# A change to a kernel

A Trainium2 kernel in raw Bass. Each change is traced through the code before it is run; then its result is given, and at the end why.

## The inputs

From the reference program:

~~~python
kernel_name = 'mk_gnn_ffn_d1_gnn_r32_45f451'
~~~

The reference program's inputs, by name, type and shape:

~~~text
x: float32 [3125, 256]
src: int32 [50000]
dst: int32 [50000]
edge_weight: float32 [50000]
L0_gnn_W1: float32 [256, 256]
L0_gnn_b1: float32 [256]
L0_gnn_W2: float32 [256, 256]
L0_gnn_b2: float32 [256]
L0_gnn_eps: float32 [1]
L0_gnn_offset: float32 [256]
L0_gnn_scale: float32 [256]
L0_ffn_Wr: float32 [256, 8]
L0_ffn_br: float32 [8]
L0_ffn_ln_g: float32 [8, 256]
L0_ffn_ln_b: float32 [8, 256]
L0_ffn_W1: float32 [8, 256, 1024]
L0_ffn_b1: float32 [8, 1024]
L0_ffn_W2: float32 [8, 1024, 256]
L0_ffn_b2: float32 [8, 256]
~~~

## The kernel

This version passes the check below. Parts that the changes do not touch are left out, as marked.

~~~python
from contextlib import ExitStack
import numpy as np
import concourse.bass as bass
from concourse import mybir
ALU = mybir.AluOpType
ACT = mybir.ActivationFunctionType
AX_X = mybir.AxisListType.X
F32 = mybir.dt.float32
F16 = mybir.dt.float16
BF16 = mybir.dt.bfloat16
I32 = mybir.dt.int32
U32 = mybir.dt.uint32
P = 128
def moe_gnn_program(nc, x, src, dst, edge_weight, gW1, gb1, gW2, gb2, geps, goffset, gscale,
                    Wr, br, ln_g, ln_b, W1, b1, W2, b2, sum_d):
    N, D = x.shape
    E = src.shape[0]
    NE, _, H = W1.shape
    KC, HC = D // P, H // P
    NT = (N + P - 1) // P
    LAST = N - (NT - 1) * P
    NB = NT
    EC = (E + P - 1) // P
    EFULL = E // P
    EREST = E - EFULL * P
    CH = (79, 104, 104, EC - 287)
    NCH = len(CH)
    T0 = [sum(CH[:c]) for c in range(NCH)]
    SN = [-(-(C + NB - 1) // 4) * 4 for C in CH]
    SB = [sum(SN[:c]) for c in range(NCH)]
    STEPS = sum(SN)
    CMAX = max(CH) + max(CH) % 2
    assert max(SN) <= P
    RG = 20
    RING = 32
# ... lines 36 to 46 stand in the diff
    RC = KTOP * NT
    FT = (N * KTOP + NE * (P - 1)) // P
    XR = 4
    FT += -FT % XR
    WSCALE = 32.0
    WE = 2 * KC * H
    assert WE == 2 * HC * D
    PREP2 = 3
    LATE = (4, 5, 6, 7, 3)
    G = 5
# ... lines 57 to 60 left out
    with ExitStack() as ctx:
        def sb(name, shape, dt):
            return ctx.enter_context(nc.sbuf_tensor(name, shape, dt))
        def sem(name):
            return ctx.enter_context(nc.semaphore(name))
        bank = [ctx.enter_context(nc.psum_tensor(f"bank{i}", [P, 512], F32)) for i in range(8)]
        Wall = sb("Wall", [P, 2 * NE * WE], F16)
        RA = sb("RA", [P, (NT + 1) * D], F32)
        RB = sb("RB", [P, NT * D], F32)
        gbuf = sb("gbuf", [P, 8, D], F32)
        stage = sb("stage", [P, KC * H], F32)
        W2BASE = NE * WE
        def f32view(t, at, n):
            return t[:, 2 * at:2 * (at + n)].bitcast(F32)
        def w2_part(e, a, part):
            pieces = Wall[:, W2BASE + e * WE + a * 2 * H:W2BASE + e * WE + (a + 1) * 2 * H]
            return pieces.rearrange("p (c two d) -> p c two d", two=2, d=D)[:, :, part, :]
        w2f = W2BASE // 2
        x_in = f32view(Wall, w2f, NT * D).rearrange("p (t d) -> p t d", d=D)
        x_parts = f32view(Wall, w2f + NT * D, NT * D).bitcast(F16).rearrange("p (t d) -> p t d", d=2 * D)
# ... lines 81 to 84 left out
        at = w2f + PREP2 * WE // 2
# ... lines 86 to 91 left out
        at = 0
        e_oh = []
# ... lines 94 to 105 stand in the diff
        at += EC * PAY
        lo_hot = f32view(Wall, at, SR * P // 2).bitcast(F16).rearrange("p (s n) -> p s n", s=SR)
        at += SR * P // 2
        lo_word = f32view(Wall, at, SR * 2 * P).rearrange("p (s k n) -> p s k n", s=SR, k=2)
        at += SR * 2 * P
        hi16 = f32view(Wall, at, SR * P // 2).bitcast(F16).rearrange("p (s n) -> p s n", s=SR)
        at += SR * P // 2
        pos_f = f32view(Wall, at, P)
        pos_i, pos_j = (f32view(Wall, at + k * P, P).bitcast(I32) for k in range(1, 3))
        at += 3 * P
        blk_h = f32view(Wall, at, (EC + 1) // 2).bitcast(F16)[:, 0:EC]
        at += (EC + 1) // 2
        blk_i = f32view(Wall, at, EC).bitcast(I32)
        at += EC
        off_zero = f32view(Wall, at, EC)
        at += EC
        w_s = f32view(Wall, at, EC)
# ... lines 123 to 126 left out
        sel = f32view(Wall, at, P).bitcast(F16)[0:NB, :]
# ... lines 128 to 136 stand in the diff
        rank_s, first_n, last_n, pairs_n, some_n, ends_n, starts_n, delta_n, shift_n, down_n = (
# ... lines 138 to 147 left out
        rec_i = rec_all[:, 0:EC].bitcast(I32)
        rec_key, rec_w, rec_r = (rec_all[:, EC + k * STEPS:EC + (k + 1) * STEPS] for k in range(3))
        at = EC + 3 * STEPS
        at += at % 2
        above_big = rec_all[:, at:at + P // 2].bitcast(BF16)
# ... lines 153 to 162 stand in the diff
        for q in range(2):
            for lst, n in ((xhi, D // 2), (xlo, D // 2), (hhi, H // 2), (hlo, H // 2)):
                lst.append(RA[:, at:at + n].bitcast(F16))
                at += n
            h32.append(RA[:, at:at + H])
            at += H
# ... lines 169 to 176 stand in the diff
        above = sb("above", [P, P], F32)
# ... lines 178 to 180 left out
        iota_h = sb("iota_h", [P, 256], F16)
# ... lines 182 to 186 left out
        w_scale = sb("w_scale", [P, 1], F32)
# ... lines 188 to 191 left out
        biasT = sb("biasT", [P, P], F32)
# ... lines 193 to 204 left out
        rstd = sb("rstd", [P, NT], F32)
        nmr = sb("nmr", [P, NT], F32)
        mean1 = sb("mean1", [P, NT], F32)
        warm = sb("warm", [P, 1], F32)
        ends = sb("ends", [P, 1], F32)
        stats = small[:, 0:NT * 6].rearrange("p (t s) -> p t s", s=6)
        at = NT * 6
        cnt, cprev, first = (small[:, at + 32 * k:at + 32 * (k + 1)] for k in range(3))
# ... lines 213 to 218 left out
        e_key, e_idx = (stage[:, (k + 1) * 400:(k + 1) * 400 + EC].bitcast(I32) for k in range(2))
        ew = stage[:, 1200:1200 + EC]
# ... lines 221 to 251 left out
        spread_built = sem("spread_built")
# ... lines 253 to 265 stand in the diff
        idx_back = sem("idx_back")
        idx_mm = sem("idx_mm")
# ... lines 268 to 277 left out
        const_done = sem("const_done")
        dve_step = sem("dve_step")
        act_step = sem("act_step")
        pool_step = sem("pool_step")
        xl_scaled = sem("xl_scaled")
        xl_done = sem("xl_done")
# ... lines 284 to 294 left out
        payload_set = sem("payload_set")
# ... lines 296 to 299 left out
        recs_taken = sem("recs_taken")
        gathered = [sem(f"gathered{j}") for j in range(RING)]
# ... lines 302 to 308 stand in the diff
        mlp_in = sem("mlp_in")
# ... lines 310 to 345 left out
        block = ctx.enter_context(nc.Block())
        FULL = (NT - 1) * P
        STORES = 16 * 2 * (NT // G + 1)
        def groups(c):
            return (CH[c] + RG - 1) // RG
# ... lines 351 to 369 stand in the diff
            sp.wait_ge(const_done, 1)
            for a, t in ((src, e_key), (dst, e_idx), (edge_weight, ew)):
                sp.dma_start(t[:, 0:EFULL], a[0:EFULL * P].rearrange("(p c) -> p c", c=EFULL)).then_inc(edges_in, 16)
            for a, t in ((src, e_key), (dst, e_idx), (edge_weight, ew)):
                sp.dma_start(t[0:EREST, EFULL:EC], a[EFULL * P:E].rearrange("(p c) -> p c", c=1)).then_inc(edges_in, 16)
            sp.wait_ge(const_done, 2)
# ... lines 376 to 408 left out
            sp.dma_start(x1[:, 0:XEARLY, :], x[0:XEARLY * P, :].rearrange("(t p) d -> p t d", p=P)).then_inc(x_early, 16)
            sp.wait_ge(b2_ready, 1)
            sp.dma_start(biasrow_d[:, 0:NE * D].rearrange("k (p c) -> p k c", p=P), b2parts[:, :, 0:BC - KC]).then_inc(b2_in, 16)
            sp.dma_start(biasrow_d[:, NE * D:].rearrange("k (p c) -> p k c", p=P), b2parts[:, :, BC - KC:BC]).then_inc(b2_in, 16)
            sp.wait_ge(b2_in, 64)
# ... lines 414 to 439 stand in the diff
                    full = G - 1 if last else G
# ... lines 441 to 450 left out
        def _(pool):
            steps = [0]
            def link(ins):
                steps[0] += 1
                ins.then_inc(pool_step, 1)
                pool.wait_ge(pool_step, steps[0])
# ... lines 457 to 485 left out
            pool.nop().then_inc(const_done, 1)
            link(pool.iota(iota_i[:, 0:NT], [[1, NT]], base=0, channel_multiplier=0))
# ... lines 488 to 497 stand in the diff
                pool.tensor_tensor(acc[:, rows, :], x_in[:, rows, :],
                                   eps1[:, 0:1].rearrange("p (a b) -> p a b", a=1).to_broadcast([P, G, D]), ALU.mult).then_inc(acc_set, 1)
            pool.wait_ge(acc_set, NT // G)
            pool.wait_ge(xl_stored, 16 * (NT // G + 1))
            for c in range(NCH):
                pool.wait_ge(recs_taken, c + 1)
                for t in range(T0[c], T0[c] + CH[c]):
                    if t >= RING:
                        of = max(k for k in range(NCH) if T0[k] <= t - RING)
# ... lines 507 to 549 left out
        def _(pe):
# ... lines 551 to 558 left out
            def column_counts(c, k):
                pe.wait_ge(oh_built, sum(groups(j) for j in range(c)) + k + 1)
                for t in group_cols(c, k):
                    m = mm(ranks[0:NB, t:t + 1], e_oh[c % 2][:, t, :], one_h[:, 0:1], start=True, stop=True)
                m.then_inc(col_counts, 1)
# ... lines 564 to 574 left out
            def places(c, k):
                n = sum(groups(j) for j in range(c)) + k
                cols = group_cols(c, k)
                w = len(cols) * NB
                pe.wait_ge(spread_built, n + 1)
                if n >= 2:
# ... lines 581 to 600 stand in the diff
                pe.wait_ge(words_built, n + 1)
# ... lines 602 to 626 left out
            def agg_step(c, i):
# ... lines 628 to 632 left out
                if i < CH[c]:
                    t = T0[c] + i
                    pe.wait_ge(gathered[t % RING], 16 * (t // RING + 1))
                o = bank[1 + n % 3][:, 0:D]
                mm(o, Sw[:, n % SWR, 0, :], ring[:, bass.ds(at, D)], start=True, stop=False)
                mm(o, Sw[:, n % SWR, 1, :], ring[:, bass.ds(at, D)], start=False, stop=False)
# ... lines 639 to 651 stand in the diff
                column_counts(0, k)
            starts_of_blocks(0)
            pe.wait_ge(w_peak, 1)
            mm(misc[0:1, 0:P], w_max[:, 0:1], ident[:, :], start=True, stop=True).then_inc(w_rows, 1)
            ends_of_pairs(0)
# ... lines 657 to 662 stand in the diff
            pe.wait_ge(scale_ready, 1)
# ... lines 664 to 670 stand in the diff
            for c in range(NCH):
                k = 0
                for i in range(SN[c]):
                    agg_step(c, i)
                    if c + 1 < NCH:
# ... lines 676 to 679 left out
                            turn_indices(c + 1)
# ... lines 681 to 687 stand in the diff
            pe.wait_ge(mlp_in, 80)
# ... lines 689 to 808 left out
        def _(act):
            act.nop().then_inc(gelu_done, 4)
# ... lines 811 to 826 stand in the diff
            act.wait_ge(act_step, 1)
            act.activation(eps1[:, :], eps1[:, :], ACT.Copy, scale=w_scale[:, 0:1]).then_inc(eps_ready, 1)
            def words(n):
# ... lines 830 to 834 left out
            def sw_low(n):
                act.wait_ge(sw_hi, n + 1)
# ... lines 837 to 843 stand in the diff
                sw_low(n)
            for c in range(NCH - 1):
                k = 0
                for i in range(SN[c]):
                    while k < CH[c + 1] and sort_tick(c, k) <= i:
                        words(T0[c + 1] + k)
# ... lines 850 to 861 stand in the diff
                if SB[-1] + i + LEAD < STEPS:
                    sw_low(SB[-1] + i + LEAD)
                if i in CONV_AT:
                    e, k, a = CONV[CONV_AT[i]]
                    if k == 0:
                        w1_high(e, a, CONV_LOAD[e, k])
# ... lines 868 to 874 stand in the diff
                if 0 <= t < NT:
# ... lines 876 to 878 left out
                    act.activation(aggT[t % 2], bank[t % 2][:, 0:D], ACT.Copy, scale=w_back[:, 0:1]).then_inc(t_out, 1)
# ... lines 880 to 946 left out
        def _(dve):
            steps = [0]
            def link(ins):
                steps[0] += 1
                ins.then_inc(dve_step, 1)
                dve.wait_ge(dve_step, steps[0])
# ... lines 953 to 961 left out
            def column_hots(c, k):
                cols = group_cols(c, k)
                n, c0 = len(cols), T0[c] + k * RG
                dve.tensor_tensor(e_oh[c % 2][:, cols[0]:cols[-1] + 1, :],
                                  blk_h[:, c0:c0 + n].rearrange("p (t a) -> p t a", a=1).to_broadcast([P, n, NB]),
                                  iota_h[:, 0:NB].rearrange("p (a b) -> p a b", a=1).to_broadcast([P, n, NB]),
                                  ALU.is_equal).then_inc(oh_built, 1)
# ... lines 969 to 989 left out
            def codes(c):
                C, S = CH[c], SN[c]
                dve.wait_ge(pair_ends, c + 1)
                link(dve.tensor_copy(ends_n, ranks[0:NB, 164:165]))
                link(dve.tensor_tensor(starts_n, ends_n, pairs_n, ALU.subtract))
# ... lines 995 to 1023 stand in the diff
                dve.nop().then_inc(steps_ready, 1)
            def spread(c, k):
                cols = group_cols(c, k)
                n, w = sum(groups(j) for j in range(c)) + k, len(cols)
# ... lines 1028 to 1035 stand in the diff
                n, w = sum(groups(j) for j in range(c)) + k, len(cols)
                dve.wait_ge(place_mm, n + 1)
                dve.tensor_reduce(pos_f[:, cols[0]:cols[-1] + 1], bank[4 + n % 2][:, 0:w * NB].rearrange("p (t b) -> p t b", b=NB),
                                  AX_X, ALU.max).then_inc(place_taken, 1)
            def lanes(c):
                C, c0 = CH[c], T0[c]
                dve.wait_ge(place_taken, sum(groups(j) for j in range(c + 1)))
                link(dve.tensor_scalar(pos_i[:, 0:C], pos_f[:, 0:C], -BIG, None, ALU.add))
                link(dve.tensor_scalar(pos_j[:, 0:C], pos_i[:, 0:C], P - 1, None, ALU.bitwise_and))
                link(dve.tensor_copy(epay[:, c0:c0 + C, 0], pos_j[:, 0:C]))
                link(dve.tensor_scalar(pos_j[:, 0:C], pos_i[:, 0:C], 7, P - 1, ALU.arith_shift_right, ALU.bitwise_and))
                link(dve.tensor_scalar(pos_i[:, 0:C], pos_i[:, 0:C], SHIFT, None, ALU.arith_shift_right))
# ... lines 1048 to 1055 stand in the diff
                    bases(c)
                if i == at["codes"]:
# ... lines 1058 to 1067 stand in the diff
                m0, v0, m1, v1 = (stats[:, lo:hi, k] for k in (1, 2, 4, 5))
# ... lines 1069 to 1079 left out
            def coefficients(nth, lo, hi):
                dve.wait_ge(root_done, nth)
                refine(rstd[:, lo:hi], lnt[:, 2, lo:hi], lnt[:, 1, lo:hi])
                link(dve.scalar_tensor_tensor(out=nmr[:, lo:hi], in0=lnt[:, 0, lo:hi], scalar=-0.5, in1=rstd[:, lo:hi],
# ... lines 1084 to 1104 stand in the diff
            link(dve.tensor_scalar(w_exp[:, 1:2], w_exp[:, 0:1], -1.0, 268.0, ALU.mult, ALU.add))
            link(dve.tensor_scalar(w_scale[:, :].bitcast(I32), w_exp[:, 1:2], 23, None, ALU.logical_shift_left))
# ... lines 1107 to 1126 stand in the diff
                    dve.bn_stats(stats[:, t, :], x_in[:, t, :]).then_inc(stats_done, 1)
                dve.wait_ge(stats_done, hi)
# ... lines 1129 to 1139 stand in the diff
                    dve.wait_ge(sort_mm, n - SR + 1)
                dve.tensor_scalar(lo_hot[:, s, :], iota_h[:, 0:P], epay[:, n, 0:1], None, ALU.is_equal).then_inc(hot_built, 1)
                dve.tensor_scalar(hi16[:, s, 0:SN[c]], iota_h[:, 0:SN[c]], epay[:, n, 1:2], None, ALU.is_equal).then_inc(sort_built, 1)
            def records(c):
                S, at = SN[c], slice(SB[c], SB[c] + SN[c])
                dve.wait_ge(sort_mm, T0[c] + CH[c])
                node, high, index, low = (bank[0][:, j * P:j * P + S] for j in range(PAY))
                if c:
                    dve.wait_ge(idx_turned, c)
                dve.tensor_copy(idx_s[:, 0:S], index)
                dve.tensor_copy(rec_w[:, at], high)
                dve.tensor_copy(rec_key[:, at], node)
                link(dve.tensor_copy(pos_f[:, 0:S], low))
                dve.nop().then_inc(idx_out, 1)
                link(dve.scalar_tensor_tensor(out=rec_r[:, at], in0=rec_w[:, at], scalar=0.0, in1=rec_w[:, at],
                                              op0=ALU.is_equal, op1=ALU.add))
                link(dve.reciprocal(rec_r[:, at], rec_r[:, at]))
                link(dve.tensor_tensor(rec_r[:, at], rec_r[:, at], pos_f[:, 0:S], ALU.mult))
            def indices_back(c):
                dve.wait_ge(idx_turned, c + 1)
                dve.wait_ge(steps_ready, c + 1)
                link(dve.tensor_copy(idx_t[0:SN[c], :], bank[7][0:SN[c], 0:P]))
                dve.nop().then_inc(idx_back, 1)
            def indices(c):
                C, c0 = CH[c], T0[c]
                dve.wait_ge(idx_mm, c + 1)
                link(dve.tensor_scalar(pos_f[:, 0:C], bank[7][:, P:P + C], 0.0, -float(P), ALU.is_gt, ALU.mult))
# ... lines 1167 to 1217 stand in the diff
                sw_high(n)
            for c in range(NCH):
# ... lines 1220 to 1226 stand in the diff
                            k += 1
                        if i == records_tick(c):
                            records(c + 1)
                        if i == records_tick(c) + 2:
# ... lines 1231 to 1245 stand in the diff
                    for part in range(3):
# ... lines 1247 to 1249 left out
                    dve.nop().then_inc(b2_ready, 1)
# ... lines 1251 to 1427 left out
def kernel(**inputs):
# ... lines 1429 to 1433 left out
    for name, a in inputs.items():
        a = np.ascontiguousarray(a)
        arrays[f"in_{name}"] = a
        args.append(nc.dram_tensor(f"in_{name}", a.shape, mybir.dt.from_np(a.dtype), kind="ExternalInput").ap())
# ... lines 1438 to 1441 left out
~~~

## The check

Each version is built for the chip and then run in the instruction-level simulator with its race detector on. The run must end, and the outputs must be finite and agree with the reference within bounds. A version can fail by a data race, a semaphore race, a deadlock, NaN or inf, wrong values, a read of memory that it has not written, or a refusal by the build. The simulator fills memory that was never written with NaN and refuses most reads of bytes that still belong to an earlier tile.

## Change 1, to the kernel above

~~~diff
--- before.py
+++ after.py
@@ -36,11 +36,13 @@
     LEAD = 6
     SWR = 8
     LAG = 4
+    XL_AT = 14
     SR = 8
     PACK = 4
     KOFF = (NT // 2 + 1) * P
     BIG = float(1 << 20)
     SHIFT = 14
+    LOW = 11
     XSCALE = 1024.0
     KTOP = 2
     LN_EPS, GNN_EPS = 1e-5, 1e-10
@@ -94,12 +96,19 @@
         for k in range(2):
             e_oh.append(f32view(Wall, at, CMAX * NB // 2).bitcast(F16).rearrange("p (t b) -> p t b", b=NB))
             at += CMAX * NB // 2
+        N2 = 32 + NB
         spread_d = []
         for k in range(3):
-            spread_d.append(f32view(Wall, at, RG * NB)[0:NB, :].rearrange("p (t b) -> p t b", b=NB))
-            at += RG * NB
+            spread_d.append(f32view(Wall, at, RG * NB // 2).bitcast(F16)[0:N2, :].rearrange("p (t b) -> p t b", b=NB))
+            at += RG * NB // 2
         incl, base = (f32view(Wall, at + k * P, P)[0:NB, :] for k in range(2))
-        at += 2 * P
+        base_i, high_i = (f32view(Wall, at + k * P, P).bitcast(I32)[0:NB, :] for k in range(2, 4))
+        at += 4 * P
+        base_h = f32view(Wall, at, P // 2).bitcast(F16)[0:N2, :]
+        at += P // 2
+        unit_h = f32view(Wall, at, P // 2).bitcast(F16)[0:N2, :]
+        own_h = f32view(Wall, at + P // 2, P // 2).bitcast(F16)[0:N2, 0:NB]
+        at += P
         PAY = 4
         epay = f32view(Wall, at, EC * PAY).rearrange("p (c k) -> p c k", k=PAY)
         e16 = f32view(Wall, at, EC * PAY).bitcast(F16).rearrange("p (c k two) -> p c k two", k=PAY, two=2)
@@ -128,9 +137,9 @@
         at += P
         after = f32view(Wall, at, P).bitcast(F16)[0:NB, :]
         at += P
-        row_b, row_t = (f32view(Wall, at + k * P, P)[0:1, :] for k in range(2))
-        row_i = f32view(Wall, at + 2 * P, P)[0:1, :].bitcast(I32)
-        at += 3 * P
+        row_t = f32view(Wall, at, P)[0:1, :]
+        row_i = f32view(Wall, at + P, P)[0:1, :].bitcast(I32)
+        at += 2 * P
         small25 = f32view(Wall, at, 64)[0:NB, :]
         at += 64
         assert at <= w2f
@@ -153,10 +162,10 @@
         iota_k = rec_all[:, at + P // 2:at + P].bitcast(F16)
         assert at + P <= 8 * D
         SWF = SWR * 2 * P // 2
-        TABF = STEPS // PACK
-        XEARLY = (NT * D - SWF - 2 * TABF) // D
+        TABF = STEPS + STEPS // PACK
+        XEARLY = (NT * D - SWF - TABF) // D
         Sw = RB[:, NT * D - SWF:NT * D].bitcast(F16).rearrange("p (s k n) -> p s k n", s=SWR, k=2)
-        blk_tab, slot_tab = (RB[0:1, NT * D - SWF - k * TABF:NT * D - SWF - (k - 1) * TABF].bitcast(I32) for k in (1, 2))
+        blk_tab, slot_tab = (RB[0:1, NT * D - SWF - lo:NT * D - SWF - hi].bitcast(I32) for lo, hi in ((STEPS, 0), (TABF, STEPS)))
         xs = [RA[:, q * D:(q + 1) * D] for q in range(XR)]
         at = XR * D
         xhi, xlo, hhi, hlo, h32, ysb = [], [], [], [], [], []
@@ -169,8 +178,9 @@
             ysb.append(RA[:, at:at + D])
             at += D
         assert at <= NT * D
-        def w2_staged(a):
-            return stage[:, a * H:(a + 1) * H].rearrange("p (c d) -> p c d", d=D)
+        stages = [stage[:, :], f32view(Wall, (NE - 1) * WE // 2, KC * H)]
+        def w2_staged(a, load=0):
+            return stages[load % 2][:, a * H:(a + 1) * H].rearrange("p (c d) -> p c d", d=D)
         aggT, h1T, xT = ([rec_all[:, (2 * k + q) * D:(2 * k + q + 1) * D] for q in range(2)] for k in range(3))
         ident = sb("ident", [P, P], F32)
         ones = sb("ones", [P, P], F32)
@@ -253,13 +263,13 @@
         place_mm = sem("place_mm")
         place_taken = sem("place_taken")
         eps_in = sem("eps_in")
-        x_read = sem("x_read")
         w_peak = sem("w_peak")
         w_rows = sem("w_rows")
         w_tops = sem("w_tops")
         scale_ready = sem("scale_ready")
         scale_mm = sem("scale_mm")
         hi_rows = sem("hi_rows")
+        xl_rows = sem("xl_rows")
         sw_hi = sem("sw_hi")
         idx_out = sem("idx_out")
         idx_turned = sem("idx_turned")
@@ -302,7 +312,7 @@
         sw_built = sem("sw_built")
         agg_mm = sem("agg_mm")
         agg_added = sem("agg_added")
-        staged = sem("staged")
+        staged = [sem(f"staged{k}") for k in range(2)]
         w_hi = sem("w_hi")
         w_done = sem("w_done")
         b1_mm = sem("b1_mm")
@@ -351,19 +361,28 @@
         def group_cols(c, k):
             return range(k * RG, min((k + 1) * RG, CH[c]))
         def sort_tick(c, k):
-            return 1 + k * (CH[c] - 14) // CH[c + 1]
+            return 1 + k * (CH[c] - 22) // CH[c + 1]
         def records_tick(c):
             return sort_tick(c, CH[c + 1] - 1) + LAG + 2
         def rank_ticks(c):
-            n = groups(c)
-            return dict(total=n + 2, start=n + 4, base=n + 6, ends=n + 8, codes=n + 10, row=n + 12, table=n + 14,
-                        spread=n + 11, place=n + 13, take=n + 14, words=2 * n + 15)
+            n, whole = groups(c), CH[c - 2] if c > 1 else CH[0] - SR + 5
+            at = dict(total=3 * n + 2, start=3 * n + 4, base=3 * n + 6, ends=3 * n + 9, codes=3 * n + 12, row=3 * n + 15,
+                      spread=3 * n + 16, place=3 * n + 18, table=3 * n + 20, take=3 * n + 23)
+            every = (whole - 6 - at["take"]) // n
+            at.update(every=every, words=at["take"] + every * (n - 1) + 2)
+            assert at["words"] <= whole - 3
+            return at
+        def part_of(i, first, every, n):
+            k, off = divmod(i - first, every)
+            return k if off == 0 and 0 <= k < n else None
         CONV = [(e, k, a) for e in range(NE) for k in range(2 if e < PREP2 else 1) for a in range(2)]
         CONV_LOAD = {}
         for e, k, a in CONV:
             CONV_LOAD.setdefault((e, k), len(CONV_LOAD))
-        CONV_AT = {4 + 11 * j // 2: j for j in range(len(CONV))}
+        CONV_AT = {8 + 11 * (j // 2) + j % 2: j for j in range(len(CONV))}
         assert max(CONV_AT) < SN[-1]
+        def LATE_LOAD(g):
+            return 2 * ((len(CONV_LOAD) + 1) // 2 + g)
         LATE_AT = {2 + 4 * j: j for j in range(2 * (len(LATE) - 1))}
         @block.sync
         def _(sp):
@@ -414,26 +433,28 @@
             sp.dma_start(gb2_rows, biasrow_d[:, NE * D:]).then_inc(mlp_in, 16)
             sp.wait_ge(payload_set, 1)
             sp.wait_ge(bias_mm, 2)
-            def load_w1(e):
-                sp.dma_start(stage[:, :].rearrange("p (c h) -> p c h", c=KC),
-                             W1[e, :, :].rearrange("(c p) h -> p c h", p=P)).then_inc(staged, 16)
-            def load_w2(e):
-                sp.dma_start(stage[:, :].rearrange("p (c d) -> p c d", c=HC),
-                             W2[e, :, :].rearrange("(c p) d -> p c d", p=P)).then_inc(staged, 16)
+            def load_w1(e, n):
+                sp.dma_start(stages[n % 2].rearrange("p (c h) -> p c h", c=KC),
+                             W1[e, :, :].rearrange("(c p) h -> p c h", p=P)).then_inc(staged[n % 2], 16)
+            def load_w2(e, n):
+                sp.dma_start(stages[n % 2].rearrange("p (c d) -> p c d", c=HC),
+                             W2[e, :, :].rearrange("(c p) d -> p c d", p=P)).then_inc(staged[n % 2], 16)
             for (e, k), n in CONV_LOAD.items():
-                if n:
-                    sp.wait_ge(w_done, 2 * n)
+                if n == 1:
+                    sp.wait_ge(recs_taken, NCH)
+                if n >= 2:
+                    sp.wait_ge(w_done, 2 * (n - 1))
                 if k == 0:
-                    load_w1(e)
+                    load_w1(e, n)
                 else:
-                    load_w2(e)
+                    load_w2(e, n)
             sp.wait_ge(x1_cleared, 1)
             sp.dma_start(x1[:, XEARLY:NT - 1, :], x[XEARLY * P:FULL, :].rearrange("(t p) d -> p t d", p=P)).then_inc(x_late, 16)
             sp.dma_start(x1[0:LAST, NT - 1, :], x[FULL:N, :]).then_inc(x_late, 16)
             for g in range(NT // G):
                 if g < len(LATE):
                     sp.wait_ge(w_done, len(CONV) + 2 * g)
-                    load_w2(LATE[g])
+                    load_w2(LATE[g], LATE_LOAD(g))
                 for rows, dst_d, ready in ((x1, sum_d, x1_done), (xn, xn_d, norm_out)):
                     sp.wait_ge(ready, G * (g + 1))
                     last = g == NT // G - 1
@@ -488,10 +509,19 @@
             pool.tensor_scalar(tile_at[:, :], iota_i[:, 0:NT], float(P), None, ALU.mult)
             pool.tensor_scalar(spare[:, :], part_i[:, :], float(N + 1), None, ALU.add)
             link(pool.memset(one_b[:, :], 1.0))
+            link(pool.memset(unit_h, 0.0))
+            link(pool.memset(unit_h[0:NB, :], 1.0))
+            link(pool.memset(unit_h[32:N2, :], float(1 << LOW)))
+            link(pool.memset(base_h, 0.0))
+            link(pool.memset(own_h, 0.0))
+            link(pool.tensor_copy(own_h[0:NB, :], ident[0:NB, 0:NB]))
+            link(pool.tensor_copy(own_h[32:N2, :], ident[32:N2, 32:N2]))
             pool.nop().then_inc(const_done, 1)
             for t in range(NT):
                 pool.wait_ge(hi_rows, t + 1)
-                pool.tensor_tensor(x_parts[:, t, D:2 * D], x_in[:, t, :], x_parts[:, t, 0:D], ALU.subtract).then_inc(xl_done, 1)
+                pool.tensor_scalar(x_in[:, t, :], x_in[:, t, :], rstd[:, t:t + 1], nmr[:, t:t + 1], ALU.mult, ALU.add
+                                   ).then_inc(xl_rows, 1)
+            pool.wait_ge(xl_rows, NT)
             pool.wait_ge(eps_ready, 1)
             for g in range(NT // G):
                 rows = slice(G * g, G * (g + 1))
@@ -581,20 +611,22 @@
                     pe.wait_ge(place_taken, n - 1)
                 o = bank[4 + n % 2][:, 0:w]
                 mm(o, above_big[:, :], e_oh[c % 2][:, cols[0]:cols[-1] + 1, :].rearrange("p t b -> p (t b)"), start=True, stop=False)
-                mm(o, ones[0:NB, :], spread_d[n % 3][:, 0:len(cols), :].rearrange("p t b -> p (t b)"),
+                mm(o, unit_h, spread_d[n % 3][:, 0:len(cols), :].rearrange("p t b -> p (t b)"),
                    start=False, stop=True).then_inc(place_mm, 1)
             def rank_part(c, i):
                 at = rank_ticks(c)
-                if 0 <= i - 1 < groups(c):
-                    column_counts(c, i - 1)
+                k = part_of(i, 2, 3, groups(c))
+                if k is not None:
+                    column_counts(c, k)
                 if i == at["start"]:
                     starts_of_blocks(c)
                 if i == at["ends"]:
                     ends_of_pairs(c)
                 if i == at["row"]:
                     row_of_codes(c)
-                if 0 <= i - at["place"] < groups(c):
-                    places(c, i - at["place"])
+                k = part_of(i, at["place"], at["every"], groups(c))
+                if k is not None:
+                    places(c, k)
             def sort_step(c, k):
                 n, s = T0[c] + k, (T0[c] + k) % SR
                 pe.wait_ge(sort_built, n + 1)
@@ -639,13 +671,14 @@
                 mm(o, Sw[:, n % SWR, 0, :], ring[:, bass.ds(at + D, D)], start=False, stop=True).then_inc(agg_mm, 1)
             def ln_b_product(j):
                 e, k, a = CONV[j]
-                pe.wait_ge(staged, 16 * (CONV_LOAD[e, k] + 1))
+                load = CONV_LOAD[e, k]
+                pe.wait_ge(staged[load % 2], 16 * (load // 2 + 1))
                 if j:
                     pe.wait_ge(w_done, j)
                 for hc in range(HC // 2):
                     for kc in range(KC):
                         w = kc * H + (HC // 2 * a + hc) * P
-                        m = mm(misc[:, hc:hc + 1], stage[:, w:w + P],
+                        m = mm(misc[:, hc:hc + 1], stages[load % 2][:, w:w + P],
                                biasT[:, 80 + KC * e + kc:81 + KC * e + kc], start=kc == 0, stop=kc == KC - 1)
                 m.then_inc(b1_mm, 1)
             for k in range(groups(0)):
@@ -657,6 +690,7 @@
             pe.wait_ge(w_tops, 1)
             mm(misc[:, 200:201], ones[0:1, :], w_top, start=True, stop=True).then_inc(scale_mm, 1)
             row_of_codes(0)
+            pe.wait_ge(const_done, 4)
             for k in range(groups(0)):
                 places(0, k)
             pe.wait_ge(small_in, 96)
@@ -664,7 +698,8 @@
             nc.tensor.transpose(misc[:, 0:P], rows_in, ident[:, :]).then_inc(bias_mm, 1)
             for i in range(CH[0]):
                 sort_step(0, i)
-                rank_part(1, i)
+                if i >= SR:
+                    rank_part(1, i - SR)
             pe.wait_ge(bias_mm, 2)
             turn_indices(0)
             indices_by_tile(0)
@@ -681,7 +716,7 @@
                         if i == records_tick(c) + 3:
                             indices_by_tile(c + 1)
                     if c + 2 < NCH:
-                        rank_part(c + 2, i - 2)
+                        rank_part(c + 2, i)
                     if c + 1 == NCH and i + 1 in CONV_AT and CONV[CONV_AT[i + 1]][1] == 0:
                         ln_b_product(CONV_AT[i + 1])
             pe.wait_ge(agg_added, STEPS)
@@ -811,16 +846,13 @@
             def root(nth, lo, hi):
                 act.wait_ge(var_ready, nth)
                 act.activation(rstd[:, lo:hi], lnt[:, 2, lo:hi], ACT.Sqrt).then_inc(root_done, 1)
+            def rows_high(lo, hi, nth):
+                act.wait_ge(xl_scaled, nth)
+                for t in range(lo, hi):
+                    act.activation(x_parts[:, t, 0:D], x_in[:, t, :], ACT.Identity, bias=nmr[:, t:t + 1], scale=rstd[:, t:t + 1]
+                                   ).then_inc(hi_rows, 1)
             root(1, 0, 2 * G)
-            root(2, 2 * G, NT)
-            for t in range(NT):
-                if t in (0, 2 * G):
-                    act.wait_ge(xl_scaled, 1 if t == 0 else 2)
-                act.activation(x_parts[:, t, 0:D], x_in[:, t, :], ACT.Identity, bias=nmr[:, t:t + 1], scale=rstd[:, t:t + 1]
-                               ).then_inc(x_read, 1)
-                act.wait_ge(x_read, t + 1)
-                act.activation(x_in[:, t, :], x_in[:, t, :], ACT.Identity, bias=nmr[:, t:t + 1], scale=rstd[:, t:t + 1]
-                               ).then_inc(hi_rows, 1)
+            rows_high(0, 2 * G, 1)
             act.wait_ge(eps_in, 16)
             act.wait_ge(scale_ready, 1)
             act.activation(eps1[:, :], eps1[:, :], ACT.Copy, bias=1.0).then_inc(act_step, 1)
@@ -837,7 +869,10 @@
                 act.activation(Sw[:, n % SWR, 1, :], Sw[:, n % SWR, 0, :], ACT.Copy, scale=rec_r[:, n:n + 1]).then_inc(sw_built, 1)
             for n in range(CH[0]):
                 words(n)
-                if n == 8:
+                if n == SR - 1:
+                    root(2, 2 * G, NT)
+                    rows_high(2 * G, NT, 2)
+                if n == SR:
                     act.wait_ge(bias_mm, 1)
                     act.activation(biasT[:, :], bank[7][:, 0:P], ACT.Copy).then_inc(bias_mm, 1)
             for n in range(LEAD):
@@ -850,12 +885,15 @@
                         k += 1
                     sw_low(SB[c] + i + LEAD)
             def w1_high(e, a, load):
-                act.wait_ge(staged, 16 * (load + 1))
-                act.activation(Wall[:, e * WE + a * H:e * WE + (a + 1) * H], stage[:, a * H:(a + 1) * H], ACT.Copy,
+                act.wait_ge(staged[load % 2], 16 * (load // 2 + 1))
+                if e == NE - 1:
+                    assert load % 2 == 0
+                    act.wait_ge(w_done, 2 * load)
+                act.activation(Wall[:, e * WE + a * H:e * WE + (a + 1) * H], stages[load % 2][:, a * H:(a + 1) * H], ACT.Copy,
                                scale=biasT[:, 64 + KC * e + a:65 + KC * e + a]).then_inc(w_hi, 1)
             def w2_high(e, a, load):
-                act.wait_ge(staged, 16 * (load + 1))
-                act.activation(w2_part(e, a, 0), w2_staged(a), ACT.Copy, scale=WSCALE).then_inc(w_hi, 1)
+                act.wait_ge(staged[load % 2], 16 * (load // 2 + 1))
+                act.activation(w2_part(e, a, 0), w2_staged(a, load), ACT.Copy, scale=WSCALE).then_inc(w_hi, 1)
             act.wait_ge(g_scaled, 1)
             act.wait_ge(recs_taken, NCH)
             for i in range(SN[-1]):
@@ -868,7 +906,7 @@
                     else:
                         w2_high(e, a, CONV_LOAD[e, k])
             def late(j):
-                w2_high(LATE[j // 2], j % 2, len(CONV_LOAD) + j // 2)
+                w2_high(LATE[j // 2], j % 2, LATE_LOAD(j // 2))
             act.wait_ge(agg_added, STEPS)
             for n in range(-2, NT + 2 * G + 3):
                 t = n + 2
@@ -995,29 +1033,30 @@
                 link(dve.tensor_tensor(delta_n, starts_n, first_n, ALU.subtract))
                 link(dve.tensor_copy(delta_h, delta_n))
                 link(dve.tensor_scalar(shift_n, delta_n, float(1 << SHIFT), None, ALU.mult))
-                link(dve.tensor_scalar(base[:, 0:C], base[:, 0:C], shift_n, None, ALU.add))
-                link(dve.tensor_scalar(after[:, 0:S], iota_h[0:NB, 0:S], starts_n, None, ALU.is_ge))
+                link(dve.tensor_scalar(base_i[:, 0:C], base[:, 0:C], shift_n, None, ALU.add))
+                dve.tensor_scalar(after[:, 0:S], iota_h[0:NB, 0:S], starts_n, None, ALU.is_ge)
+                dve.tensor_scalar(high_i[:, 0:C], base_i[:, 0:C], LOW, None, ALU.arith_shift_right)
+                link(dve.tensor_scalar(base_i[:, 0:C], base_i[:, 0:C], (1 << LOW) - 1, None, ALU.bitwise_and))
+                dve.tensor_copy(base_h[0:NB, 0:C], base_i[:, 0:C])
+                dve.tensor_copy(base_h[32:N2, 0:C], high_i[:, 0:C])
                 link(dve.scalar_tensor_tensor(out=sel[:, 0:S], in0=iota_h[0:NB, 0:S], scalar=ends_n, in1=after[:, 0:S],
                                               op0=ALU.is_lt, op1=ALU.mult))
                 dve.nop().then_inc(codes_ready, 1)
-            def pack(row, table, radix):
-                four = row.rearrange("p (h k) -> p h k", k=PACK)
-                for k in range(PACK - 2, -1, -1):
-                    link(dve.scalar_tensor_tensor(out=table if k == 0 else four[:, :, k], in0=four[:, :, k + 1],
-                                                  scalar=float(radix), in1=four[:, :, k], op0=ALU.mult, op1=ALU.add))
             def step_table(c):
                 C, S = CH[c], SN[c]
                 h = slice(SB[c] // PACK, (SB[c] + S) // PACK)
                 dve.wait_ge(code_row, c + 1)
-                link(dve.tensor_scalar(row_b[:, 0:S], ranks[0:1, 192:192 + S], -1.0, float(NB), ALU.mult, ALU.add))
+                link(dve.tensor_scalar(blk_tab[:, SB[c]:SB[c] + S], ranks[0:1, 192:192 + S], -float(D), float(NB * D), ALU.mult, ALU.add))
                 link(dve.scalar_tensor_tensor(out=row_t[:, 0:S], in0=ranks[0:1, 320:320 + S], scalar=-1.0, in1=iota_h[0:1, 0:S],
                                               op0=ALU.mult, op1=ALU.add))
                 link(dve.tensor_tensor(tile_col[0:S, :], part_i[0:S, :], ranks[0:S, 450:451], ALU.subtract))
                 link(dve.tensor_scalar(row_i[:, 0:S], row_t[:, 0:S], float(C - 1), float(T0[c]), ALU.min, ALU.add))
                 link(dve.tensor_scalar(row_i[:, 0:S], row_i[:, 0:S], RING - 1, None, ALU.bitwise_and))
                 link(dve.tensor_copy(row_t[:, 0:S], row_i[:, 0:S]))
-                pack(row_b[:, 0:S], blk_tab[:, h], 32)
-                pack(row_t[:, 0:S], slot_tab[:, h], RING)
+                four = row_t[:, 0:S].rearrange("p (h k) -> p h k", k=PACK)
+                for k in range(PACK - 2, -1, -1):
+                    link(dve.scalar_tensor_tensor(out=slot_tab[:, h] if k == 0 else four[:, :, k], in0=four[:, :, k + 1],
+                                                  scalar=float(RING), in1=four[:, :, k], op0=ALU.mult, op1=ALU.add))
                 if c >= 2:
                     dve.wait_ge(idx_mm, c - 1)
                 link(dve.tensor_scalar(tile_hot[c % 2][0:S, 0:C], iota_f[0:S, 0:C], tile_col[0:S, :], None, ALU.is_equal))
@@ -1028,8 +1067,8 @@
                 if n >= 3:
                     dve.wait_ge(place_mm, n - 2)
                 dve.tensor_tensor(spread_d[n % 3][:, 0:w, :],
-                                  base[:, cols[0]:cols[-1] + 1].rearrange("p (t a) -> p t a", a=1).to_broadcast([NB, w, NB]),
-                                  ident[0:NB, 0:NB].rearrange("p (a b) -> p a b", a=1).to_broadcast([NB, w, NB]),
+                                  base_h[:, cols[0]:cols[-1] + 1].rearrange("p (t a) -> p t a", a=1).to_broadcast([N2, w, NB]),
+                                  own_h.rearrange("p (a b) -> p a b", a=1).to_broadcast([N2, w, NB]),
                                   ALU.mult).then_inc(spread_built, 1)
             def take_places(c, k):
                 cols = group_cols(c, k)
@@ -1048,8 +1087,9 @@
                 link(dve.tensor_tensor(epay[:, c0:c0 + C, 1], pos_j[:, 0:C], pos_i[:, 0:C], ALU.add))
             def rank_part(c, i):
                 at = rank_ticks(c)
-                if 0 <= i < groups(c):
-                    column_hots(c, i)
+                k = part_of(i, 0, 3, groups(c))
+                if k is not None:
+                    column_hots(c, k)
                 if i == at["total"]:
                     totals(c)
                 if i == at["base"]:
@@ -1058,10 +1098,12 @@
                     codes(c)
                 if i == at["table"]:
                     step_table(c)
-                if 0 <= i - at["spread"] < groups(c):
-                    spread(c, i - at["spread"])
-                if 0 <= i - at["take"] < groups(c):
-                    take_places(c, i - at["take"])
+                k = part_of(i, at["spread"], at["every"], groups(c))
+                if k is not None:
+                    spread(c, k)
+                k = part_of(i, at["take"], at["every"], groups(c))
+                if k is not None:
+                    take_places(c, k)
                 if i == at["words"]:
                     lanes(c)
             def moments(lo, hi):
@@ -1084,21 +1126,29 @@
                                               op0=ALU.mult, op1=ALU.mult))
             for k in range(groups(0)):
                 column_hots(0, k)
+            def node_and_index(at):
+                link(dve.tensor_scalar(blk_i[:, at], e_key[:, at], P - 1, None, ALU.bitwise_and))
+                dve.tensor_scalar(e16[:, at, 2, 1], blk_i[:, at], float(P), None, ALU.add)
+                link(dve.tensor_scalar(off_zero[:, at], e_idx[:, at], float(KOFF), float(P), ALU.is_ge, ALU.mult))
+                dve.scalar_tensor_tensor(out=e16[:, at, 3, 1], in0=e_idx[:, at], scalar=-float(KOFF), in1=off_zero[:, at],
+                                         op0=ALU.add, op1=ALU.add)
+            def weight_halves(at):
+                link(dve.tensor_scalar(w_s[:, at], ew[:, at], w_scale[:, 0:1], None, ALU.mult))
+                link(dve.tensor_copy(e16[:, at, 2, 0], w_s[:, at]))
+                link(dve.tensor_tensor(e16[:, at, 3, 0], w_s[:, at], e16[:, at, 2, 0], ALU.subtract))
+            head, rest = slice(0, CH[0]), slice(CH[0], EC)
             dve.tensor_reduce(w_max[:, 0:1], ew, AX_X, ALU.max)
             link(dve.tensor_reduce(w_max[:, 1:2], ew, AX_X, ALU.min))
             link(dve.scalar_tensor_tensor(out=w_max[:, 0:1], in0=w_max[:, 1:2], scalar=-1.0, in1=w_max[:, 0:1],
                                           op0=ALU.mult, op1=ALU.max))
             dve.nop().then_inc(w_peak, 1)
-            link(dve.tensor_scalar(blk_i, e_key, P - 1, None, ALU.bitwise_and))
-            link(dve.tensor_scalar(e16[:, :, 2, 1], blk_i, float(P), None, ALU.add))
             totals(0)
             dve.wait_ge(w_rows, 1)
             link(dve.tensor_reduce(w_top, bank[7][0:1, 0:P], AX_X, ALU.max))
             link(dve.tensor_scalar(w_top, w_top, 1e-20, None, ALU.max))
             dve.nop().then_inc(w_tops, 1)
-            link(dve.tensor_scalar(off_zero, e_idx, float(KOFF), float(P), ALU.is_ge, ALU.mult))
-            link(dve.scalar_tensor_tensor(out=e16[:, :, 3, 1], in0=e_idx, scalar=-float(KOFF), in1=off_zero, op0=ALU.add, op1=ALU.add))
             bases(0)
+            node_and_index(head)
             dve.wait_ge(scale_mm, 1)
             link(dve.tensor_copy(w_max[:, 0:1], bank[7][:, 200:201]))
             link(dve.tensor_scalar(w_exp[:, 0:1], w_max[:, 0:1].bitcast(I32), 23, 255, ALU.arith_shift_right, ALU.bitwise_and))
@@ -1107,20 +1157,12 @@
             link(dve.tensor_scalar(w_exp[:, 0:1], w_exp[:, 0:1], -14.0 - 10.0, None, ALU.add))
             link(dve.tensor_scalar(w_back[:, :].bitcast(I32), w_exp[:, 0:1], 23, None, ALU.logical_shift_left))
             dve.nop().then_inc(scale_ready, 1)
-            link(dve.tensor_scalar(w_s, ew, w_scale[:, 0:1], None, ALU.mult))
-            link(dve.tensor_copy(e16[:, :, 2, 0], w_s))
+            dve.wait_ge(const_done, 4)
             codes(0)
-            link(dve.tensor_tensor(e16[:, :, 3, 0], w_s, e16[:, :, 2, 0], ALU.subtract))
-            dve.nop().then_inc(payload_set, 1)
             for k in range(min(groups(0), 3)):
                 spread(0, k)
-            step_table(0)
-            for k in range(groups(0)):
-                if k >= 3:
-                    spread(0, k)
-                take_places(0, k)
-            lanes(0)
-            for h, (lo, hi) in enumerate(((0, 2 * G), (2 * G, NT))):
+            weight_halves(head)
+            def row_moments(h, lo, hi):
                 for t in range(lo, hi):
                     if t % G == 0:
                         dve.wait_ge(x_group[t // G], 32 if t // G == NT // G - 1 else 16)
@@ -1129,11 +1171,21 @@
                 moments(lo, hi)
                 link(dve.tensor_scalar(lnt[:, 2, lo:hi], lnt[:, 2, lo:hi], LN_EPS, None, ALU.add))
                 dve.nop().then_inc(var_ready, 1)
+            row_moments(0, 0, 2 * G)
+            step_table(0)
+            for k in range(groups(0)):
+                if k >= 3:
+                    spread(0, k)
+                take_places(0, k)
+            lanes(0)
             def scaled_coefficients(nth, lo, hi):
                 coefficients(nth, lo, hi)
                 link(dve.tensor_scalar(rstd[:, lo:hi], rstd[:, lo:hi], XSCALE, None, ALU.mult))
                 link(dve.tensor_scalar(nmr[:, lo:hi], nmr[:, lo:hi], XSCALE, None, ALU.mult))
                 dve.nop().then_inc(xl_scaled, 1)
+            def row_low(t):
+                dve.wait_ge(xl_rows, t + 1)
+                dve.tensor_tensor(x_parts[:, t, D:2 * D], x_in[:, t, :], x_parts[:, t, 0:D], ALU.subtract).then_inc(xl_done, 1)
             def sort_build(n):
                 s, c = n % SR, max(k for k in range(NCH) if T0[k] <= n)
                 if n >= SR:
@@ -1167,51 +1219,52 @@
                 link(dve.scalar_tensor_tensor(out=rec_i[:, c0:c0 + C], in0=bank[7][:, P:P + C], scalar=float(KOFF), in1=pos_f[:, 0:C],
                                               op0=ALU.add, op1=ALU.add))
                 dve.nop().then_inc(recs_taken, 1)
+            scaled_coefficients(1, 0, 2 * G)
             for n in range(CH[0]):
-                if n == 1:
-                    scaled_coefficients(1, 0, 2 * G)
-                if n == 3:
+                if n == SR:
+                    row_moments(1, 2 * G, NT)
+                    node_and_index(rest)
                     scaled_coefficients(2, 2 * G, NT)
-                rank_part(1, n)
+                    weight_halves(rest)
+                    dve.nop().then_inc(payload_set, 1)
+                if n >= SR:
+                    rank_part(1, n - SR)
                 sort_build(n)
+                if 0 <= n - XL_AT < NT:
+                    row_low(n - XL_AT)
             records(0)
             indices_back(0)
             indices(0)
-            words = {}
-            def block_of(n):
-                h, k = divmod(n, PACK)
-                if h not in words:
-                    words[h] = dve.value_load(blk_tab[0:1, h:h + 1], min_val=0, max_val=32 ** PACK - 1)
-                return nc.s_assert_within((words[h] // 32 ** k) % 32, min_val=0, max_val=NT,
-                                          skip_runtime_bounds_check_because="a step's block is one of NT or the one after them")
             def sw_high(n):
                 if n >= SWR:
                     dve.wait_ge(agg_mm, n - SWR + 1)
                 dve.tensor_scalar(Sw[:, n % SWR, 0, :], iota_k[:, :], rec_key[:, n:n + 1], rec_w[:, n:n + 1],
                                   ALU.is_equal, ALU.mult).then_inc(sw_hi, 1)
-            def agg_add(n):
+            def rows_of(n):
+                return dve.value_load(blk_tab[0:1, n:n + 1], min_val=0, max_val=NB * D)
+            def agg_add(n, at):
                 dve.wait_ge(agg_mm, n + 1)
                 if n:
                     dve.wait_ge(agg_added, n)
-                a = RA[:, bass.ds(block_of(n) * D, D)]
+                a = RA[:, bass.ds(at, D)]
                 dve.tensor_tensor(a, a, bank[1 + n % 3][:, 0:D], ALU.add).then_inc(agg_added, 1)
             def w1_low(j):
-                e, _, a = CONV[j]
+                e, k, a = CONV[j]
                 dve.wait_ge(w_hi, j + 1)
                 dve.scalar_tensor_tensor(out=Wall[:, e * WE + (KC + a) * H:e * WE + (KC + a + 1) * H],
-                                         in0=stage[:, a * H:(a + 1) * H], scalar=biasT[:, 64 + KC * e + a:65 + KC * e + a],
+                                         in0=stages[CONV_LOAD[e, k] % 2][:, a * H:(a + 1) * H], scalar=biasT[:, 64 + KC * e + a:65 + KC * e + a],
                                          in1=Wall[:, e * WE + a * H:e * WE + (a + 1) * H],
                                          op0=ALU.mult, op1=ALU.subtract)
                 dve.wait_ge(b1_mm, 2 * e + a + 1)
                 at = e * HC + a * (HC // 2)
                 dve.tensor_tensor(b1T[:, at:at + HC // 2], biasT[:, at:at + HC // 2],
                                   bank[7][:, 0:HC // 2], ALU.add).then_inc(w_done, 1)
-            def w2_low(e, a, n):
+            def w2_low(e, a, n, load):
                 dve.wait_ge(w_hi, n + 1)
-                dve.scalar_tensor_tensor(out=w2_part(e, a, 1), in0=w2_staged(a), scalar=WSCALE, in1=w2_part(e, a, 0),
+                dve.scalar_tensor_tensor(out=w2_part(e, a, 1), in0=w2_staged(a, load), scalar=WSCALE, in1=w2_part(e, a, 0),
                                          op0=ALU.mult, op1=ALU.subtract).then_inc(w_done, 1)
             def late(j):
-                w2_low(LATE[j // 2], j % 2, len(CONV) + j)
+                w2_low(LATE[j // 2], j % 2, len(CONV) + j, 0)
             dve.wait_ge(acc_set, NT // G)
             link(dve.memset(RA[:, NT * D:], 0.0))
             for n in range(LEAD):
@@ -1220,7 +1273,7 @@
                 k = 0
                 for i in range(SN[c]):
                     if c + 2 < NCH:
-                        rank_part(c + 2, i - 2)
+                        rank_part(c + 2, i)
                     if c + 1 < NCH:
                         while k < CH[c + 1] and sort_tick(c, k) <= i:
                             sort_build(T0[c + 1] + k)
@@ -1231,15 +1284,16 @@
                             indices_back(c + 1)
                         if i == records_tick(c) + 4:
                             indices(c + 1)
+                    at = rows_of(SB[c] + i)
                     if SB[c] + i + LEAD < STEPS:
                         sw_high(SB[c] + i + LEAD)
-                    agg_add(SB[c] + i)
+                    agg_add(SB[c] + i, at)
                     if c + 1 == NCH and i in CONV_AT:
                         e, k2, a = CONV[CONV_AT[i]]
                         if k2 == 0:
                             w1_low(CONV_AT[i])
                         else:
-                            w2_low(e, a, CONV_AT[i])
+                            w2_low(e, a, CONV_AT[i], CONV_LOAD[e, k2])
                 if c == 0:
                     dve.wait_ge(b2_in, 32)
                     link(dve.tensor_scalar(b2raw[:, 0:BC - KC], b2raw[:, 0:BC - KC], WSCALE, None, ALU.mult))
~~~

### Trace

1. The diff, hunk by hunk.
 - Constants `XL_AT = 14`, `LOW = 11`.
 - Scratch in `Wall`: `spread_d` becomes fp16 on 57 partitions. `base_i`, `high_i`, `base_h`, `unit_h`, `own_h` are new and `row_b` goes.
 - Tables in `RB`: `blk_tab` holds one word per step, `slot_tab` stays packed, `XEARLY` shrinks.
 - `stages` gains a second staging buffer in expert NE-1's W1 area.
 - Semaphores: `x_read` removed, `xl_rows` added, `staged` split in two.
 - `sort_tick` uses `CH[c] - 22`. `rank_ticks` is stretched, with `every` and `part_of`. `CONV_AT` and `LATE_LOAD` change.
 - SP: weight loads alternate between stages.
 - Pool: fills the new constants, scales `x_in` in place.
 - PE: `places` uses `unit_h`; `rank_part` ticks and offsets change.
 - ACT: `rows_high` in two halves, the second after `words(7)`.
 - DVE: `codes`, `step_table`, `spread`, split payload, `row_low`, `rows_of`, and `rank_part(c + 2, i)` in place of `i - 2`.

2. Sizes. `CH` starts 79, 104, 104. `small25` and the radix 32 fit NT = NB = 25; KC = 2 gives D = 256. `SN` starts 104, 128, 128. `groups(0)` = 98 // 20 = 4, and `groups(1)` = `groups(2)` = 123 // 20 = 6. If EC = 391, STEPS = 488 and TABF = 488 + 122 = 610, so XEARLY = (6400 - 1024 - 610) // 256 = 18. Rows end at 4608 and the tables start at 4766, so they are disjoint.

3. Split of `base`. Is the sum exact in fp16? A place is below 2^14 plus delta * 2^14. With `LOW = 11` the low part is at most 2047 and the high part a few hundred, both exact in fp16. `unit_h` carries 1 on rows 0..24 and 2048 on rows 32..56, and `own_h` has the identity in both. Rows 25..31 are zeroed by the memsets of `unit_h`, `base_h` and `own_h`. The product is low + 2048 * high, accumulated in fp32 PSUM. This closes. PE and DVE wait `const_done` 4; the earlier increments are partly left out, so that count is not checked.

4. `codes`: `high_i` is computed from `base_i` without a link, then `base_i` is masked in place with one. Is the write after read a hazard? The Trainium skill ("VectorE: DVE Perf Modes") warns of a read after write with no semaphore and says a next op normally starts after the pipe empties. It names no failure of a write after a read here. The linked wait follows both instructions before `high_i` is read. A small doubt stays, because the removed `x_read` wait guarded exactly such a pair on ACT.

5. ACT and DVE crossing at n = 7 and 8. ACT does `words(7)`, then `root(2, ...)` waits `var_ready` 2. DVE reaches `row_moments(1, ...)` at n = 8, having built 0..7 with no wait on `sort_mm`, then waits `root_done` 2. ACT has passed `words(7)`, since `hot_built` is 8. No cycle shows. `row_low(t)` runs at n = 14..38 and waits `xl_rows`, fed by Pool from `hi_rows`. `xl_done` now needs PE to be past `small_in` 96; the SP order of those transfers is left out.

6. Pool overwrites `x_in` only after `hi_rows` t + 1, which is ACT's completed read. `row_low` reads after `xl_rows`. The `acc` products only read `x_in`. This closes.

7. Stages. Loads 0, 2, 4 use stage 0 and loads 1, 3 use stage 1. Load n waits `w_done` 2(n - 1), so load n - 2 is consumed. `staged[load % 2]` reaches 16 * (load // 2 + 1). Load 1 also waits `recs_taken` NCH, after the scratch is finished with. This closes.

8. `rows_of` loads up to NB * D = 6400, and `RA` has 6656 columns, so the slice of 256 fits. The load precedes `agg_add` and the table was written through links.

9. Ticks of `rank_part(1, n - SR)`: whole = 79 - 8 + 5 = 76, take = 3 * 6 + 23 = 41, every = (76 - 6 - 41) // 6 = 4, words = 41 + 20 + 2 = 63. The loop reaches tick 70, so `lanes(1)` runs before `records(0)`. Place k at 36 + 4k precedes take k at 41 + 4k, and spread k at 34 + 4k precedes place k. This closes.

10. Ticks of `rank_part(2, i)` during chunk 0. Here whole = `CH[0]` = 79, every = (79 - 6 - 41) // 6 = 32 // 6 = 5. Takes fall at 41, 46, 51, 56, 61, 66 and `lanes(2)` at words = 41 + 25 + 2 = 68. The assertion 68 <= 76 holds.

11. Which scratch lives from take to lanes? `take_places` writes `pos_f[:, cols[0]:cols[-1] + 1]` and `lanes` reads `pos_f[:, 0:C]`. Does something else write `pos_f` in ticks 41..68 of chunk 0? `records` has `link(dve.tensor_copy(pos_f[:, 0:S], low))` and `indices` has `link(dve.tensor_scalar(pos_f[:, 0:C], bank[7][:, P:P + C], ...))`. There is one `pos_f`, P words wide.

12. When do they run? `sort_tick(0, 103)` = 1 + 103 * 57 // 104 = 1 + 56 = 57. `records_tick(0)` = 57 + 4 + 2 = 63. So `records(1)` runs at tick 63 and overwrites columns 0..127, destroying takes 0..4. Take 5 at tick 66 restores columns 100..103 only. `indices(1)` at tick 67 overwrites columns 0..103. `lanes(2)` at 68 reads nothing but 0 or -128.

13. Did the old schedule avoid this? Old takes were at 20..25 and words at 27, each shifted by 2, with `records_tick(0)` = 1 + 64 + 6 = 71. The lifetimes were apart. The stretch to 68 and the move of records to 63 bring the overlap.

14. Effect. `pos_i` = 0 - 2^20 gives `pos_j` = 0 and step field 0 + (-64) = -64, which matches no `iota_h` column. With -128 the fields are lane 0 and 127 - 65 = 62. So chunk 2's edges are dropped, or piled into lane 0 of step 62. Nearly all 104 * 128 edges of that chunk are lost from the aggregation. The summed index at that slot may leave the table; the gather's bound handling is left out.

15. Chunk 1 with `rank_part(3, i)`: `records_tick(1)` = 1 + 81 + 6 = 88. If `CH[3]` = 104, every = 57 // 6 = 9 and words = 88. `rank_part` stands before `records` in the loop body, so this one just escapes.

16. Weighing. Every `pos_f` access is on DVE through links and semaphores, so no race is seen in it, and no wait is lost. The overwrite at ticks 63 and 67 before `lanes(2)` at 68 is certain on every schedule. The values are finite, so the forecast is an aggregation missing chunk 2 and outputs outside the bounds. Second is an out-of-range or overflowing gather index from the same fault. The `base_i` pair and the unseen SP order rank last.

Verdict before the run: it gives wrong values (chance of passing: 7 in 100).

### Result

The version failed with a data race.

~~~text
RaceCondition: Single-core race (core 0)
WRITE(Wall) without proper synchronization with prior op WRITE(Wall) which is DVE instruction #788, but this WRITE is only synchronized with DVE instructions through #787.
Prior Instruction I-26635 : DVE TensorReduce wait:S[place_mm]>=16 out=[dt.float32@Wall_set+8790:[[32768, 128], [1, 4]]] in=[dt.float32@bank5_set:[[512, 128], [25, 4], [1, 25]]] op=AluOpType.max axis=AxisListType.X  update:S[place_taken]++1
Current Instruction I-26655 : DVE TensorScalarPtr wait:S[idx_mm]>=2 out=[dt.float32@Wall_set+8690:[[32768, 128], [1, 104]]] in=[dt.float32@bank7_set+128:[[512, 128], [1, 104]], 0, -128] op0=AluOpType.is_gt reverse0=False op1=AluOpType.mult reverse1=False apply_transpose=False is_tensor_scalar_addr=False is_scalar_tensor_tensor=False is_tensor_tensor_scan=False negate_second_output=False  update:S[dve_step]++1
~~~

## Trying a fix

Steps 11 to 13 found it: `place_mm` 16 is take 5 of chunk 2, writing `pos_f` from column 100 (8790 - 8690); `idx_mm` 2 is `indices(1)`, writing columns 0 to 103 one tick later. A wait alone would leave the takes overwritten, so `records` and `indices` need scratch of their own.

~~~diff
--- before.py
+++ after.py
@@ -1202,10 +1202,10 @@
                 dve.tensor_copy(rec_w[:, at], high)
                 dve.tensor_copy(rec_key[:, at], node)
-                link(dve.tensor_copy(pos_f[:, 0:S], low))
+                link(dve.tensor_copy(off_zero[:, 0:S], low))
                 dve.nop().then_inc(idx_out, 1)
                 link(dve.scalar_tensor_tensor(out=rec_r[:, at], in0=rec_w[:, at], scalar=0.0, in1=rec_w[:, at],
                                               op0=ALU.is_equal, op1=ALU.add))
                 link(dve.reciprocal(rec_r[:, at], rec_r[:, at]))
-                link(dve.tensor_tensor(rec_r[:, at], rec_r[:, at], pos_f[:, 0:S], ALU.mult))
+                link(dve.tensor_tensor(rec_r[:, at], rec_r[:, at], off_zero[:, 0:S], ALU.mult))
             def indices_back(c):
                 dve.wait_ge(idx_turned, c + 1)
@@ -1216,6 +1216,6 @@
                 C, c0 = CH[c], T0[c]
                 dve.wait_ge(idx_mm, c + 1)
-                link(dve.tensor_scalar(pos_f[:, 0:C], bank[7][:, P:P + C], 0.0, -float(P), ALU.is_gt, ALU.mult))
-                link(dve.scalar_tensor_tensor(out=rec_i[:, c0:c0 + C], in0=bank[7][:, P:P + C], scalar=float(KOFF), in1=pos_f[:, 0:C],
+                link(dve.tensor_scalar(off_zero[:, 0:C], bank[7][:, P:P + C], 0.0, -float(P), ALU.is_gt, ALU.mult))
+                link(dve.scalar_tensor_tensor(out=rec_i[:, c0:c0 + C], in0=bank[7][:, P:P + C], scalar=float(KOFF), in1=off_zero[:, 0:C],
                                               op0=ALU.add, op1=ALU.add))
                 dve.nop().then_inc(recs_taken, 1)
~~~

`pos_f` then belongs to `take_places` and `lanes` alone. `off_zero` spans EC words on all partitions, and its last printed use is `node_and_index(rest)`, well before `records(0)`, with links between. Each new use is linked and ends before the last `recs_taken`, so the weight conversions stay behind it. No space is added. The risks are a left-out line that also uses `off_zero`, and a second fault of this large change that the race stopped from showing. Chance of passing: 77 in 100.

The patched version passed the check.

The run confirms that separate scratch removes the reported race and that the outputs stay within bounds; the patched version was not run on a chip. The patch cures the fault: the places survive until `lanes(2)`, and no wait is added. It keeps the stretched ticks and gives up only `off_zero` as free space once payloads are built. New words in `Wall`, as wide as `pos_f`, could serve too, if `assert at <= w2f` still held with them; the left-out lines hide how much room remains.

## Why change 1 failed

The deciding rule is the message's: two DVE writes of the same bytes need a wait or an explicit drain between them that covers the first.

The reduce in `take_places` ends in `.then_inc(place_taken, 1)` and has no link. Before the change, chunk 2's takes ended at tick 27 of chunk 0 and `lanes(2)`, which waits for all of them, ran at 29. `records(1)` came only at 71.

A chip would be harmed even in perfect DVE order, since `lanes(2)` reads overwritten places; that follows from the code, not run.

The trace in hindsight. Steps 10 to 12 reached the real overlap, with the right ticks 63, 66, 67 and 68. Step 16 went wrong: "Every `pos_f` access is on DVE through links and semaphores, so no race is seen in it". It assumed without checking that a wait covers each take. The only DVE wait printed on `place_taken` is in `lanes`, one tick after `indices(1)`. Listing the waits between ticks 66 and 67 would have shown it: `agg_add(66)` waits for adds only through tick 65, and the `idx_mm` wait comes from PE index work. The race stands before `lanes(2)` can yield a wrong value, so it is met first.

Step 15 rests on an assumed `CH[3]` = 104. Its result, words at 88, also comes out for five groups: 38 + 4 * 12 + 2 = 88. The bad gather index that step 16 ranks second would stem from the same overwrite, which the patched version no longer has.

To carry over. When a schedule is stretched, compare the live span of each shared scratch buffer with every other writer's tick. Where two spans meet on one engine, look for a wait that covers the last unlinked write before choosing wrong values over a race.
